# A change to a kernel

A Trainium2 kernel in raw Bass. Each change is traced through the code before it is run; then its result is given, and at the end why.

## The inputs

From the reference program:

~~~python
kernel_name = 'mk_audio_tower_d1_tok_audfeat512_r4_f71301'
~~~

The reference program's inputs, by name, type and shape:

~~~text
x: float32 [64, 750, 64]
L0_tok_weight: float32 [128, 192]
L0_tok_bias: float32 [1, 128]
L0_attn_f_in_proj: float32 [512, 128]
L0_attn_f_conv_w: float32 [256, 4]
L0_attn_f_conv_b: float32 [256]
L0_attn_f_x_proj: float32 [40, 256]
L0_attn_f_dt_w: float32 [256, 8]
L0_attn_f_dt_b: float32 [256]
L0_attn_f_A_log: float32 [256, 16]
L0_attn_f_Dv: float32 [256]
L0_attn_f_out_proj: float32 [128, 256]
L0_attn_b_in_proj: float32 [512, 128]
L0_attn_b_conv_w: float32 [256, 4]
L0_attn_b_conv_b: float32 [256]
L0_attn_b_x_proj: float32 [40, 256]
L0_attn_b_dt_w: float32 [256, 8]
L0_attn_b_dt_b: float32 [256]
L0_attn_b_A_log: float32 [256, 16]
L0_attn_b_Dv: float32 [256]
L0_attn_b_out_proj: float32 [128, 256]
L0_attn_ln_g: float32 [128]
L0_attn_ln_b: float32 [128]
L0_ffn_W: float32 [7, 160, 160]
L0_ffn_b: float32 [7, 160]
~~~

## The kernel

This version passes the check below. Parts that the changes do not touch are left out, as marked.

~~~python
from contextlib import ExitStack
import concourse.bass as bass
from concourse import mybir
F32 = mybir.dt.float32
BF16 = mybir.dt.bfloat16
ALU = mybir.AluOpType
ACT = mybir.ActivationFunctionType
SEQS, T, DM = 64, 250, 128
K2 = 96
DI, NS, RANK = 256, 16, 8
TAPS = 4
SC = 2
TC = SC * T
NCH = SEQS // SC
PHASES = 2 * NCH
TP, NT = 125, 4
PAD = TAPS - 1
TW = T + 2 * PAD
# ... lines 19 to 44 stand in the diff
    found = []
    for r in sorted(table):
        for phase, at in ((m, k), (m + 1, k - UNITS)):
            done = 0
            for step, count in table[r]:
                if step == at and phase < PHASES:
                    found += [(phase, r, n) for n in range(done, done + count)]
                done += count
    return found
# ... lines 54 to 64 left out
def w_count(table, m, r):
    return m * len(table) + sorted(table).index(r) + 1
def b_products(n):
# ... lines 68 to 92 stand in the diff
    return JOB[j] + 1
def drained_at(*j):
    return JOB[j] // 2 + 1
def audio_tower_kernel(nc, x_t, tok_w, tok_b, dirs, ln_g, ln_b, eye, eye3, minus_eye, out):
    with ExitStack() as ctx:
        def sb(name, shape, dt=F32):
            return ctx.enter_context(nc.sbuf_tensor(name, shape, dt))
        def sem(name):
            return ctx.enter_context(nc.semaphore(name))
        tokw = sb("tokw", [K2 + 1, 2, DM])
        lng = sb("lng", [TP, DM])
        lnb = sb("lnb", [TP, DM])
        ident = sb("ident", [128, 128])
        eyes = sb("eyes", [K2, 32])
# ... lines 107 to 113 stand in the diff
        dtw = sb("dtw", [XR, 2, DI])
        dtb = sb("dtb", [128, 2, 2])
        a_neg = sb("a_neg", [128, 2, 2, NS])
        dskip = sb("dskip", [128, 2, 2])
        skipw = sb("skipw", [128, 2, 2, 128])
# ... lines 119 to 127 stand in the diff
        minus_mean = sb("minus_mean", [TP, 3, NT])
        vareps = sb("vareps", [TP, 3, NT])
        rstd = sb("rstd", [TP, 3, NT])
        shift = sb("shift", [TP, 3, NT])
        gain = sb("gain", [TP, NT])
        xc = [sb(f"xc{j}", [128, 2, TC]) for j in range(3)]
        gate = [sb(f"gate{j}", [128, 2, TC]) for j in range(3)]
        delta = [sb(f"delta{j}", [128, 2, TC]) for j in range(2)]
        u = [sb(f"u{j}", [128, 2, TC]) for j in range(2)]
        ut = [sb(f"ut{j}", [TP, NT, DI]) for j in range(2)]
        bt = [sb(f"bt{j}", [TP, NT, NS]) for j in range(2)]
        w = [sb(f"w{j}", [TP, 2, NT, DI]) for j in range(WRING)]
        parts = [sb(f"parts{j}", [K2, TC], BF16) for j in range(2)]
        c_all = sb("c_all", [128, CRING, 2, TC])
        cwb = c_all[:].rearrange("p j n t -> p (j n t)")[:, 0:2 * TAPS * DI].rearrange("p (d k e) -> p d k e", d=2, k=TAPS)
# ... lines 143 to 150 stand in the diff
        g_ps = [ctx.enter_context(nc.psum_tensor(f"g_ps{j}", [128, 2 * BANK], F32)) for j in range(2)]
        y_ps = [ctx.enter_context(nc.psum_tensor(f"y_ps{j}", [128, BANK], F32)) for j in range(2)]
        m_ps = [ctx.enter_context(nc.psum_tensor(f"m_ps{j}", [128, BANK], F32)) for j in range(2)]
        loaded = sem("loaded")
        setup_dve = sem("setup_dve")
        setup_act = sem("setup_act")
        setup_pool = sem("setup_pool")
        x_loaded = sem("x_loaded")
        c_written = sem("c_written")
        c_ready = [sem(f"c_ready{j}") for j in range(CRING)]
        job_filled = sem("job_filled")
        drained = [sem(f"drained{j}") for j in range(2)]
        ln_step = [sem(f"ln_step{n}") for n in range(3)]
# ... lines 164 to 170 stand in the diff
        b_filled = sem("b_filled")
        dbx_ready = sem("dbx_ready")
        da_ready = sem("da_ready")
        scanned = sem("scanned")
        hc_ready = sem("hc_ready")
        summed = sem("summed")
        yt_ready = sem("yt_ready")
        s_ready = sem("s_ready")
        q_ready = sem("q_ready")
        h1_step = sem("h1_step")
        h1_ready = sem("h1_ready")
        out_ready = sem("out_ready")
        out_stored = sem("out_stored")
# ... lines 184 to 198 stand in the diff
        def _(sp):
            sp.dma_start(xin[0:K2], x_v[0]).then_inc(x_loaded, 16)
            for dst, src in loads:
                sp.dma_start(dst, src).then_inc(loaded, 16)
            def fetch(c):
                sp.wait_ge(job_filled, filled_at("tokens", c - 1, 0))
                sp.dma_start(xin[0:K2], x_v[c]).then_inc(x_loaded, 16)
# ... lines 206 to 208 left out
            def write_c(m):
                wait_drained(sp, "xproj", m, 0)
                if m > 1:
                    sp.wait_ge(hc_ready, UNITS * (m - 1))
                sp.dma_start(c_rows[m % 2], dbl[NS:2 * NS, :]).then_inc(c_written, 16)
            def spread_c(pair):
                m, r = divmod(pair, PAIRS)
                if r == 0:
                    sp.wait_ge(c_written, 16 * (m + 1))
                if pair >= CRING:
                    sp.wait_ge(hc_ready, 2 * (pair - CRING) + 2)
                rows = c_rows[m % 2][2 * r:2 * r + 2, :]
# ... lines 221 to 226 stand in the diff
            for m in range(PHASES):
                i, d = divmod(m, 2)
                for k in range(UNITS):
                    if k == STORE and d == 1 and i > 0:
                        store(i - 1)
                    if k == XPROJ + 1 and m + 1 < PHASES:
                        write_c(m + 1)
# ... lines 234 to 241 stand in the diff
        def _(pe):
            pe.wait_ge(loaded, LOADED)
            def bank(*j):
                if JOB[j] >= 2:
                    pe.wait_ge(drained[bank_of(*j)], drained_at(*j) - 1)
                return m_ps[bank_of(*j)]
            def turned(dst, src, rows, first=True, last=True):
                return pe.matmul(dst, src, ident[0:rows, 0:rows], start=first, stop=last, is_transpose=True,
                                 skip_group_check=True)
            def tokens(c):
                pe.wait_ge(x_loaded, 16 * (c + 1))
                m = bank("tokens", c, 0)
                for j in range(NT):
                    for half_k in range(2):
                        rows = K2 + half_k
                        mm = pe.matmul(m[0:TP, j * DM:(j + 1) * DM], xin[0:rows, half_k, j * TP:(j + 1) * TP],
                                       tokw[0:rows, half_k, :], start=half_k == 0, stop=half_k == 1)
                mm.then_inc(job_filled, 1)
            def turn(c):
                pe.wait_ge(z_ready, c + 1)
                m = bank("turn", c, 0)
                for j in range(NT):
                    mm = pe.transpose(m[:, j * TP:(j + 1) * TP], z[c % 3][:, j, :], ident[0:TP, 0:TP])
                mm.then_inc(job_filled, 1)
            def columns(m):
                return m[:, 0:TC].rearrange("p (s t) -> p s t", s=SC)
            def conv(p, db, part):
                d = p % 2
                if part == 0:
                    wait_drained(pe, "turn", p // 2, 0)
                m = bank("conv", p, db)
                for k in range(2 * part, 2 * part + 2):
                    moving = zt[:, :, k:k + T] if d == 0 else zt[:, :, TW - 1 - k:TW - 1 - k - T:-1]
                    mm = pe.matmul(columns(m), convw[d][:, k, db * 128:(db + 1) * 128], moving,
                                   start=k == 0, stop=k == TAPS - 1)
                if part == 1:
                    mm.then_inc(job_filled, 1)
            def gates(p, db):
# ... lines 280 to 286 stand in the diff
                for db in range(2):
                    wait_drained(pe, "conv", p, db)
                    mm = pe.matmul(m[0:XR, 0:TC], xpw[:, p % 2, db, :], xc[p % 3][:, db, :],
                                   start=db == 0, stop=db == 1)
                mm.then_inc(job_filled, 1)
            def split(p, n):
                m = bank("split", p, n)
                pe.matmul(m[0:K2, 0:TC], minus[:, n - 1, :], parts[p % 2][:], start=False, stop=True,
                          skip_group_check=True).then_inc(job_filled, 1)
            def dt_proj(p, db):
                wait_drained(pe, "xproj", p, 0)
                m = bank("dt", p, db)
                pe.matmul(m[:, 0:TC], dtw[DT0:XR, p % 2, db * 128:(db + 1) * 128], dbl[DT0:XR, :],
                          start=True, stop=True).then_inc(job_filled, 1)
            def turn_b(p):
                wait_drained(pe, "xproj", p, 0)
                m = bank("bt", p, 0)
                for j in range(NT):
                    mm = turned(m[0:TP, j * NS:(j + 1) * NS], dbl[0:NS, j * TP:(j + 1) * TP], NS)
                mm.then_inc(job_filled, 1)
            def turn_u(p, db):
                pe.wait_ge(u_ready, 2 * p + db + 1)
                m = bank("ut", p, db)
                for j in range(NT):
                    mm = turned(m[0:TP, j * 128:(j + 1) * 128], u[p % 2][:, db, j * TP:(j + 1) * TP], 128)
                mm.then_inc(job_filled, 1)
            def y_back(p, db):
                m = bank("y", p, db)
                pe.matmul(m[:, 0:TC], skipw[:, p % 2, db, :], xc[p % 3][:, db, :], start=True, stop=False,
                          skip_group_check=True)
                pe.wait_ge(yt_ready, 2 * p + db + 1)
                for j in range(NT):
                    mm = turned(m[:, j * TP:(j + 1) * TP], yts[db][:, j * 128:(j + 1) * 128], TP, first=False,
                                last=j == NT - 1)
                mm.then_inc(job_filled, 1)
            def out_proj(c, part):
                for n in range(4):
                    wait_drained(pe, "y", 2 * c + n // 2, n % 2)
                m = bank("tail", c, part)
                for j in range(2):
                    at = (2 * part + j) * TP
                    for n in range(4):
                        mm = pe.matmul(m[0:TP, j * DM:(j + 1) * DM], yg[n // 2][:, n % 2, at:at + TP],
                                       outw[:, n // 2, n % 2, :], start=n == 0, stop=n == 3)
                mm.then_inc(job_filled, 1)
            def fill_g(n):
                p, k = divmod(n, UNITS)
                r, db = divmod(k, 2)
                if n >= 2:
                    pe.wait_ge(scanned, n - 1)
                g = g_ps[n % 2]
                if r in TURNED:
                    if r in W_ACT:
                        pe.wait_ge(w_act, w_count(W_ACT, p, r))
                    else:
                        pe.wait_ge(w_pool, w_count(W_POOL, p, r))
# ... lines 343 to 362 stand in the diff
                r, db = divmod(k, 2)
                if r == 0 and p > 0:
                    pe.wait_ge(yt_ready, 2 * (p - 1) + db + 1)
# ... lines 366 to 372 stand in the diff
            tokens(0)
            turn(0)
            for db in range(2):
                conv(0, db, 0)
                conv(0, db, 1)
# ... lines 378 to 388 stand in the diff
            for m in range(PHASES):
                i, d = divmod(m, 2)
                front, more = m + 1 < PHASES, d == 0 and i + 1 < NCH
                for k in range(UNITS):
# ... lines 393 to 400 stand in the diff
                        if k == GATES:
                            gates(m + 1, 0)
# ... lines 403 to 429 stand in the diff
                add_up(n)
            y_back(PHASES - 1, 0)
            y_back(PHASES - 1, 1)
            out_proj(NCH - 1, 0)
            out_proj(NCH - 1, 1)
        @block.scalar
        def _(act):
            act.wait_ge(loaded, LOADED)
            act.activation(a_neg[:], a_neg[:], ACT.Exp).then_inc(setup_act, 1)
            def bank(*j):
# ... lines 440 to 456 stand in the diff
                m = bank("turn", c, 0)
                act.activation(zt[:, :, PAD:PAD + T], m[:, 0:TC].rearrange("p (s t) -> p s t", s=SC),
                               ACT.Copy).then_inc(drained[bank_of("turn", c, 0)], 1)
            def silus(p):
# ... lines 461 to 464 left out
                for db in range(2):
                    m = bank("conv", p, db)
                    act.activation(xc[p % 3][:, db, :], m[:, 0:TC], ACT.Silu,
                                   bias=convb[:, d, db:db + 1]).then_inc(drained[bank_of("conv", p, db)], 1)
            def gates(p, db):
# ... lines 470 to 472 left out
                act.activation(gate[p % 3][:, db, :], m[:, 0:TC],
                               ACT.Silu).then_inc(drained[bank_of("gate", p, db)], 1)
            def xproj(p):
                if p > 0:
                    act.wait_ge(job_filled, filled_at("bt", p - 1, 0))
                    act.wait_ge(c_written, 16 * p)
                if p > 1:
                    act.wait_ge(b_filled, UNITS * (p - 1))
                m = bank("xproj", p, 0)
                act.activation(dbl[:], m[0:XR, 0:TC], ACT.Copy)
                act.activation(parts[p % 2][:], m[0:K2, 0:TC],
                               ACT.Copy).then_inc(drained[bank_of("xproj", p, 0)], 1)
            def split(p, n):
                m = bank("split", p, n)
                act.activation(parts[p % 2][:], m[0:K2, 0:TC], ACT.Copy).then_inc(drained[bank_of("split", p, n)], 1)
            def softplus(p, db):
# ... lines 489 to 491 left out
                act.activation(delta[p % 2][:, db, :], m[:, 0:TC], ACT.Softplus,
                               bias=dtb[:, p % 2, db:db + 1]).then_inc(drained[bank_of("dt", p, db)], 1)
            def bt_copy(p):
                if p > 1 and W_POOL:
                    act.wait_ge(w_pool, len(W_POOL) * (p - 1))
                m = bank("bt", p, 0)
                act.activation(bt[p % 2][:].rearrange("p j n -> p (j n)"), m[0:TP, 0:NT * NS],
                               ACT.Copy).then_inc(drained[bank_of("bt", p, 0)], 1)
# ... lines 500 to 504 left out
            def make_w(p, r, n):
                e, j = divmod(n, NT)
                if n == 0:
                    wait_drained(act, "bt", p, 0)
                    wait_drained(act, "ut", p, 1)
                    if w_index(p, r) >= WRING:
                        q, v = divmod(w_index(p, r) - WRING, len(TURNED))
                        act.wait_ge(b_filled, UNITS * q + 2 * TURNED[v] + 2)
                op = act.activation(w[w_index(p, r) % WRING][:, e, j, :], ut[p % 2][:, j, :], ACT.Copy,
                                    scale=bt[p % 2][:, j, 2 * r + e:2 * r + e + 1])
                if n == 2 * NT - 1:
                    op.then_inc(w_act, 1)
            def yt_copy(p, db):
                act.wait_ge(summed, UNITS * p + UNITS - 1 + db)
                if p > 0:
                    act.wait_ge(job_filled, filled_at("y", p - 1, db))
                act.activation(yts[db][:], y_ps[db][0:TP, :], ACT.Copy).then_inc(yt_ready, 1)
            def out_half(c, part):
                if c > 0:
                    act.wait_ge(out_ready, c)
                m = bank("tail", c, part)
                act.activation(s[:, 2 * part:2 * part + 2, :].rearrange("p j n -> p (j n)"), m[0:TP, 0:2 * DM],
                               ACT.Copy, scale=0.5).then_inc(drained[bank_of("tail", c, part)], 1)
# ... lines 528 to 544 left out
            def decay(n):
                p, k = divmod(n, UNITS)
                r, db = divmod(k, 2)
                if r == 0:
                    wait_drained(act, "dt", p, db)
                if n >= RING:
# ... lines 551 to 557 stand in the diff
            tokens(0)
            norm_z(0)
            zt_copy(0)
            silus(0)
# ... lines 562 to 576 stand in the diff
                make_w(*op)
            for m in range(PHASES):
                i, d = divmod(m, 2)
                front, more = m + 1 < PHASES, d == 0 and i + 1 < NCH
                for k in range(UNITS):
# ... lines 582 to 593 stand in the diff
                            gates(m + 1, 0)
                            gates(m + 1, 1)
# ... lines 596 to 623 stand in the diff
                        if k == NORM_OUT:
                            norm_out(i - 1)
            yt_copy(PHASES - 1, 0)
            yt_copy(PHASES - 1, 1)
            out_half(NCH - 1, 0)
            out_half(NCH - 1, 1)
# ... lines 630 to 632 left out
        def _(pool):
            pool.memset(half[:], -0.5).then_inc(setup_pool, 1)
            pool.wait_ge(loaded, LOADED)
            def spread(row):
                return row[:].unsqueeze(1).broadcast_to([TP, NT, DM])
            def power(n, c):
                pool.wait_ge(ln_step[n], 2 * c + 2)
                pool.tensor_scalar(minus_mean[:, n, :], meanvar[:, n, :, 0], -1.0, None, ALU.mult)
                pool.tensor_scalar(vareps[:, n, :], meanvar[:, n, :, 1], EPS, None, ALU.add).then_inc(ln_pow[n], 1)
                pool.wait_ge(ln_pow[n], 2 * c + 1)
                pool.tensor_tensor(rstd[:, n, :], vareps[:, n, :], half[:], ALU.pow).then_inc(ln_pow[n], 1)
                pool.wait_ge(ln_pow[n], 2 * c + 2)
                if n == 2:
# ... lines 646 to 654 stand in the diff
                    pool.wait_ge(dbx_ready, b_products(UNITS * (p - 1) - 1))
                    pool.wait_ge(job_filled, filled_at("ut", p - 2, db))
                pool.tensor_tensor(u[p % 2][:, db, :], delta[p % 2][:, db, :], xc[p % 3][:, db, :],
                                   ALU.mult).then_inc(u_ready, 1)
            def make_w(p, r, n):
                e, j = divmod(n, NT)
                if n == 0:
                    wait_drained(pool, "bt", p, 0)
                    wait_drained(pool, "ut", p, 0)
                    wait_drained(pool, "ut", p, 1)
                    if w_index(p, r) >= WRING:
                        q, v = divmod(w_index(p, r) - WRING, len(TURNED))
                        pool.wait_ge(b_filled, UNITS * q + 2 * TURNED[v] + 2)
                op = pool.tensor_scalar(w[w_index(p, r) % WRING][:, e, j, :], ut[p % 2][:, j, :],
                                        bt[p % 2][:, j, 2 * r + e:2 * r + e + 1], None, ALU.mult)
                if n == 2 * NT - 1:
                    op.then_inc(w_pool, 1)
            def times_c(n):
# ... lines 673 to 680 stand in the diff
                pool.tensor_tensor(s[:], s[:], z[c % 3][:], ALU.add).then_inc(s_ready, 1)
# ... lines 682 to 692 stand in the diff
                make_w(*op)
            for m in range(PHASES):
                i, d = divmod(m, 2)
                front, more = m + 1 < PHASES, d == 0 and i + 1 < NCH
                for k in range(UNITS):
# ... lines 698 to 700 left out
                    for op in w_ops(W_POOL, m, k):
                        make_w(*op)
                    if front and k == U0:
# ... lines 704 to 717 stand in the diff
                        if d == 1 and k == POW_OUT:
                            power(2, i - 1)
            times_c(TOTAL - 1)
            add_z(NCH - 1)
            power(1, NCH - 1)
            residual(NCH - 1)
            power(2, NCH - 1)
        @block.vector
        def _(dve):
# ... lines 727 to 739 stand in the diff
                                      ALU.mult).then_inc(setup_dve, 1)
            dve.wait_ge(setup_act, 1)
            dve.tensor_scalar(a_neg[:], a_neg[:], -1.0, None, ALU.mult).then_inc(setup_dve, 1)
            def statistics(n, src, c):
                for j in range(NT):
                    op = dve.bn_stats(stats[:, n, j, :], src[:, j, :])
                op.then_inc(ln_step[n], 1)
                dve.wait_ge(ln_step[n], 2 * c + 1)
                for j in range(NT):
                    op = dve.bn_aggr(meanvar[:, n, j, :], stats[:, n, j, :])
                op.then_inc(ln_step[n], 1)
            def times_b(n):
                p, k = divmod(n, UNITS)
# ... lines 753 to 759 stand in the diff
                p, k = divmod(n, UNITS)
                dve.wait_ge(da_ready, n + 1)
                if n >= HRING:
                    dve.wait_ge(summed, n - (HRING - 1))
                if k // 2 in TURNED:
# ... lines 765 to 773 stand in the diff
                dve.wait_ge(job_filled, filled_at("y", p, db))
                if p > 1:
                    dve.wait_ge(job_filled, filled_at("tail", p // 2 - 1, 1))
                dst = yg[d][:, db, :].rearrange("p (s t) -> p s t", s=SC)
                dst = dst if d == 0 else dst[:, :, ::-1]
                y = m_ps[bank_of("y", p, db)][:, 0:TC]
                dve.tensor_tensor(dst, gate[p % 3][:, db, :].rearrange("p (s t) -> p s t", s=SC),
# ... lines 781 to 802 stand in the diff
                        statistics(1, s, i - 1)
                    if i > 0 and d == 1 and k == STATS_OUT:
                        dve.wait_ge(h1_ready, i)
# ... lines 806 to 810 left out
            for n, ready in ((1, s_ready), (2, h1_ready)):
                dve.wait_ge(ready, NCH)
                dve.wait_ge((q_ready, out_ready)[n - 1], NCH - 1)
                statistics(n, s, NCH - 1)
def kernel(x, L0_tok_weight, L0_tok_bias, L0_attn_ln_g, L0_attn_ln_b, L0_ffn_W, L0_ffn_b, **attn):
# ... lines 816 to 825 left out
    tokens = np.asarray(x).reshape(SEQS * T, 2 * K2)
# ... lines 827 to 851 left out
~~~

## The check

Each version is built for the chip and then run in the instruction-level simulator with its race detector on. The run must end, and the outputs must be finite and agree with the reference within bounds. A version can fail by a data race, a semaphore race, a deadlock, NaN or inf, wrong values, a read of memory that it has not written, or a refusal by the build. The simulator fills memory that was never written with NaN and refuses most reads of bytes that still belong to an earlier tile.

## Change 1, to the kernel above

~~~diff
--- before.py
+++ after.py
@@ -19,26 +19,25 @@
 PAIRS = NS // 2
 UNITS = 2 * PAIRS
 TOTAL = PHASES * UNITS
-UC = 2 * TC
-RING = 4
-HRING = 6
+RING = 5
+HRING = 5
 CRING = 3
-WRING = 2
+WRING = 3
 XR = 3 * 2 * NS + RANK
 DT0 = 3 * 2 * NS
 BANK = 512
-EDGE = BANK
+UC = BANK + TC
 EPS = 1e-5
 EXP_SET = 6
 SOFTPLUS_SET = 24
-DA_AHEAD = 2
+DA_AHEAD = 3
 LAG = 3
-CONV, GATES, XPROJ, SPLIT1, SPLIT2, U0, U1, Y_BACK, BT, UT0, UT1 = 0, 4, 5, 6, 7, 7, 8, 8, 9, 10, 11
-TOKENS, TAIL_AT, TURN = 0, 12, 13
-STATS_Z, TAKE_H0, POW_Z, NORM_Z = 2, 3, 5, 8
-ADD_Z, STATS_Q, POW_Q, NORM_Q = 13, 14, 15, 1
-RESIDUAL, STATS_OUT, POW_OUT, NORM_OUT, STORE = 3, 5, 6, 8, 10
-W_ACT = {1: [(-3, 2), (-2, 2), (-1, 2), (0, 2)], 3: [(1, 2), (2, 2), (3, 2), (5, 2)], 5: [(6, 2), (7, 2), (8, 2), (9, 2)], 7: [(9, 2), (10, 2), (11, 2), (12, 2)]}
+CONV, GATES, XPROJ, BT, SPLIT1, Y0, SPLIT2, Y1, DT, U0, U1, UT0, UT1 = 0, 4, 5, 6, 6, 6, 7, 8, 9, 11, 12, 13, 14
+TURN, TAIL0, TAIL1, TOKENS = 10, 11, 14, 15
+STATS_Z, POW_Z, NORM_Z = 1, 3, 8
+ADD_Z, STATS_Q, POW_Q, NORM_Q = 0, 1, 3, 5
+RESIDUAL, STATS_OUT, POW_OUT, NORM_OUT, STORE = 6, 8, 9, 11, 12
+W_ACT = {2: [(-2, 4), (-1, 4)], 4: [(0, 2), (1, 2), (2, 2), (3, 2)], 6: [(6, 3), (7, 3), (8, 2)], 7: [(10, 2), (11, 3), (12, 3)]}
 W_POOL = {}
 TURNED = sorted(list(W_ACT) + list(W_POOL))
 def w_ops(table, m, k):
@@ -68,25 +67,27 @@
     m, k = divmod(n, UNITS)
     here = [j for j in range(k + 1) if j // 2 not in TURNED]
     return m * 2 * (PAIRS - len(TURNED)) + len(here)
-def front_jobs(m):
-    return ([("conv", m, 0), ("conv", m, 1), ("gate", m, 0), ("gate", m, 1), ("xproj", m, 0),
-             ("dt", m, 0), ("split", m, 1), ("dt", m, 1), ("split", m, 2)],
-            [("bt", m, 0), ("ut", m, 0), ("ut", m, 1)])
+def front_jobs(m, y=()):
+    return ([("conv", m, 0), ("conv", m, 1), ("gate", m, 0), ("gate", m, 1), ("xproj", m, 0), ("bt", m, 0),
+             ("split", m, 1), *y[:1], ("split", m, 2), *y[1:], ("dt", m, 0), ("dt", m, 1)],
+            [("ut", m, 0), ("ut", m, 1)])
 def all_jobs():
-    early, late_ones = front_jobs(0)
-    jobs = [("tokens", 0, 0), ("turn", 0, 0)] + early + late_ones
+    early, ends = front_jobs(0, [("tokens", 1, 0), None])
+    jobs = [("tokens", 0, 0), ("turn", 0, 0)] + early + ends
     for m in range(PHASES):
         i, d = divmod(m, 2)
-        early, late_ones = front_jobs(m + 1) if m + 1 < PHASES else ([], [])
-        more = d == 0 and i + 1 < NCH
-        jobs += [("tokens", i + 1, 0)] if more else []
+        if m + 1 < PHASES:
+            early, ends = front_jobs(m + 1, [("y", m - 1, 0), ("y", m - 1, 1)] if m > 0 else [None, None])
+        else:
+            early, ends = [("y", m - 1, 0), ("y", m - 1, 1)], []
         jobs += early
-        jobs += [("y", m - 1, 0), ("y", m - 1, 1)] if m > 0 else []
-        jobs += late_ones
-        jobs += [("tail", i - 1, 0), ("tail", i - 1, 1)] if d == 0 and i > 0 else []
-        jobs += [("turn", i + 1, 0)] if more else []
+        jobs += [("turn", i + 1, 0)] if d == 0 and i + 1 < NCH else []
+        jobs += [("tail", i - 1, 0)] if d == 0 and i > 0 else []
+        jobs += ends
+        jobs += [("tail", i - 1, 1)] if d == 0 and i > 0 else []
+        jobs += [("tokens", i + 2, 0)] if d == 1 and i + 2 < NCH else []
     return jobs + [("y", PHASES - 1, 0), ("y", PHASES - 1, 1), ("tail", NCH - 1, 0), ("tail", NCH - 1, 1)]
-JOB = {j: n for n, j in enumerate(all_jobs())}
+JOB = {j: n for n, j in enumerate(all_jobs()) if j is not None}
 def bank_of(*j):
     return JOB[j] % 2
 def filled_at(*j):
@@ -107,7 +108,7 @@
         minus32 = sb("minus32", [K2, 2, K2])
         pick = sb("pick", [K2, NS, 128], BF16)
         minus = sb("minus", [K2, 2, K2], BF16)
-        inw = [sb(f"inw{d}", [128, 2 * DI]) for d in range(2)]
+        inw = [sb(f"inw{d}", [128, DI]) for d in range(2)]
         convw = [sb(f"convw{d}", [128, TAPS, DI]) for d in range(2)]
         convb = sb("convb", [128, 2, 2])
         xpw = sb("xpw", [128, 2, 2, XR])
@@ -119,9 +120,8 @@
         outw = sb("outw", [128, 2, 2, DM])
         half = sb("half", [TP, NT])
         xin = sb("xin", [K2 + 1, 2, TC])
-        h0 = sb("h0", [TP, NT, DM])
+        h0 = [sb(f"h0{j}", [TP, NT, DM]) for j in range(3)]
         z = [sb(f"z{j}", [TP, NT, DM]) for j in range(3)]
-        h0b = [sb(f"h0b{j}", [TP, NT, DM]) for j in range(3)]
         zt = sb("zt", [128, SC, TW])
         stats = sb("stats", [TP, 3, NT, 6])
         meanvar = sb("meanvar", [TP, 3, NT, 2])
@@ -143,8 +143,8 @@
         yts = [sb(f"yts{db}", [TP, NT * 128]) for db in range(2)]
         yg = [sb(f"yg{d}", [128, 2, TC]) for d in range(2)]
         dbl = sb("dbl", [XR, TC])
-        da = [sb(f"da{j}", [128, 2, SC, T]) for j in range(RING)]
-        h = [sb(f"hc{j}", [128, 2, TC]) for j in range(HRING)]
+        da = [sb(f"da{j}", [128, UC]) for j in range(RING)]
+        h = [sb(f"hc{j}", [128, 2 * BANK]) for j in range(HRING)]
         s = sb("s", [TP, NT, DM])
         out_sb = sb("out_sb", [TP, NT, DM])
         c_rows = [nc.dram_tensor(f"c_rows{j}", (NS, TC), F32, kind="Internal").ap() for j in range(2)]
@@ -164,7 +164,6 @@
         ln_pow = [sem(f"ln_pow{n}") for n in range(3)]
         ln_ready = [sem(f"ln_ready{n}") for n in range(3)]
         z_ready = sem("z_ready")
-        h0b_taken = sem("h0b_taken")
         u_ready = sem("u_ready")
         w_act = sem("w_act")
         w_pool = sem("w_pool")
@@ -184,15 +183,20 @@
         block = ctx.enter_context(nc.Block())
         out_v = out.rearrange("(c j p) n -> c p j n", j=NT, p=TP)
         x_v = x_t.rearrange("h p (c t) -> c p h t", t=TC)
+        xiw = [h[d][:, 0:DI] for d in range(2)]
         loads = [(tokw[0:K2], tok_w.rearrange("h p n -> p h n")), (tokw[K2:K2 + 1, 1, :], tok_b),
                  (lng[:], ln_g.partition_broadcast(TP)), (lnb[:], ln_b.partition_broadcast(TP)),
                  (ident[:], eye), (eyes[:], eye3), (minus32[:], minus_eye)]
         for d, (in_w, conv_w, conv_b, xproj_w, dt_w, dt_b, a_log, d_skip, out_w) in enumerate(dirs):
-            loads += [(inw[d][:], in_w), (cwb[:, d], conv_w.partition_broadcast(128)), (convb[:, d], conv_b),
+            loads += [(xiw[d], in_w[:, 0:DI]), (inw[d][:], in_w[:, DI:2 * DI]), (cwb[:, d], conv_w.partition_broadcast(128)), (convb[:, d], conv_b),
                       (xpw[:, d], xproj_w), (dtw[DT0:XR, d], dt_w), (dtb[:, d], dt_b), (a_neg[:, d], a_log),
                       (dskip[:, d], d_skip), (outw[:, d], out_w)]
         LOADED = 16 * len(loads)
-        SETUP_DVE = 1 + RING + 1 + 2 + 2 * TAPS + 1 + 4
+        SETUP_DVE = 1 + RING + 2 + 1 + 2 + 2 * TAPS + 1 + 4
+        def states(tile):
+            return tile[:, 0:TC], tile[:, BANK:UC]
+        def paired(tile):
+            return tile[:, 0:2 * BANK].rearrange("p (n t) -> p n t", n=2)[:, :, 0:TC]
         def wait_drained(eng, *j):
             eng.wait_ge(drained[bank_of(*j)], drained_at(*j))
         @block.sync
@@ -221,6 +225,7 @@
                 sp.dma_start(c_all[:, pair % CRING], rows.partition_broadcast(128)).then_inc(c_ready[pair % CRING], 16)
             fetch(1)
             write_c(0)
+            fetch(2)
             sp.wait_ge(setup_dve, SETUP_DVE)
             for pair in range(CRING):
                 spread_c(pair)
@@ -234,8 +239,8 @@
                     pair = (UNITS * m + k - 3) // 2 + CRING
                     if k % 2 == 1 and CRING <= pair < PHASES * PAIRS:
                         spread_c(pair)
-                    if k == TOKENS + 2 and d == 0 and i + 2 < NCH:
-                        fetch(i + 2)
+                    if k == UNITS - 1 and d == 1 and i + 3 < NCH:
+                        fetch(i + 3)
             store(NCH - 1)
             sp.wait_ge(out_stored, 16 * NCH)
         @block.tensor
@@ -280,7 +285,7 @@
                 d = p % 2
                 m = bank("gate", p, db)
                 moving = zt[:, :, PAD:PAD + T] if d == 0 else zt[:, :, PAD + T - 1:PAD - 1:-1]
-                pe.matmul(columns(m), inw[d][:, DI + db * 128:DI + (db + 1) * 128], moving,
+                pe.matmul(columns(m), inw[d][:, db * 128:(db + 1) * 128], moving,
                           start=True, stop=True).then_inc(job_filled, 1)
             def xproj(p):
                 m = bank("xproj", p, 0)
@@ -343,20 +348,14 @@
                     src = w[w_index(p, r) % WRING]
                     for e in range(2):
                         for j in range(NT):
-                            at = e * TC + j * TP
-                            cut = EDGE - at if at < EDGE < at + TP else TP
-                            tile = src[:, e, j, db * 128:(db + 1) * 128]
-                            for c0, c1 in ((0, cut), (cut, TP)) if cut < TP else ((0, TP),):
-                                mm = pe.matmul(g[:, at + c0:at + c1], tile, ident[0:TP, c0:c1], start=True, stop=True,
-                                               is_transpose=cut == TP, skip_group_check=True)
+                            at = e * BANK + j * TP
+                            mm = turned(g[:, at:at + TP], src[:, e, j, db * 128:(db + 1) * 128], TP)
                     mm.then_inc(b_filled, 1)
                 else:
                     if k <= 1:
                         wait_drained(pe, "split", p, 2)
                     pe.matmul(g[:, 0:TC], pick[:, 2 * r, :], parts[p % 2][:], start=True, stop=True)
-                    pe.matmul(g[:, TC:EDGE], pick[:, 2 * r + 1, :], parts[p % 2][:, 0:EDGE - TC],
-                              start=True, stop=True)
-                    pe.matmul(g[:, EDGE:UC], pick[:, 2 * r + 1, :], parts[p % 2][:, EDGE - TC:TC],
+                    pe.matmul(g[:, BANK:UC], pick[:, 2 * r + 1, :], parts[p % 2][:],
                               start=True, stop=True).then_inc(b_filled, 1)
             def add_up(n):
                 p, k = divmod(n, UNITS)
@@ -366,7 +365,7 @@
                 pe.wait_ge(hc_ready, n + 1)
                 for e in range(2):
                     for j in range(NT):
-                        mm = turned(y_ps[db][0:TP, j * 128:(j + 1) * 128], h[n % HRING][:, e, j * TP:(j + 1) * TP], 128,
+                        mm = turned(y_ps[db][0:TP, j * 128:(j + 1) * 128], states(h[n % HRING])[e][:, j * TP:(j + 1) * TP], 128,
                                     first=r == 0 and e == 0 and j == 0, last=r == PAIRS - 1 and e == 1)
                 mm.then_inc(summed, 1)
             pe.wait_ge(setup_dve, SETUP_DVE)
@@ -378,11 +377,12 @@
             gates(0, 0)
             gates(0, 1)
             xproj(0)
+            turn_b(0)
+            split(0, 1)
+            tokens(1)
+            split(0, 2)
             dt_proj(0, 0)
-            split(0, 1)
             dt_proj(0, 1)
-            split(0, 2)
-            turn_b(0)
             turn_u(0, 0)
             turn_u(0, 1)
             fill_g(0)
@@ -393,8 +393,6 @@
                     n = UNITS * m + k
                     if n + 1 < TOTAL:
                         fill_g(n + 1)
-                    if more and k == TOKENS:
-                        tokens(i + 1)
                     if front:
                         if CONV <= k < CONV + 4:
                             conv(m + 1, (k - CONV) // 2, (k - CONV) % 2)
@@ -403,27 +401,32 @@
                             gates(m + 1, 1)
                         if k == XPROJ:
                             xproj(m + 1)
-                        if k == SPLIT1:
-                            dt_proj(m + 1, 0)
-                            split(m + 1, 1)
-                            dt_proj(m + 1, 1)
-                        if k == SPLIT2:
-                            split(m + 1, 2)
-                    if m > 0 and k == Y_BACK:
-                        y_back(m - 1, 0)
-                        y_back(m - 1, 1)
-                    if front:
                         if k == BT:
                             turn_b(m + 1)
+                        if k == SPLIT1:
+                            split(m + 1, 1)
+                    if m > 0 and k == Y0:
+                        y_back(m - 1, 0)
+                    if front and k == SPLIT2:
+                        split(m + 1, 2)
+                    if m > 0 and k == Y1:
+                        y_back(m - 1, 1)
+                    if front and k == DT:
+                        dt_proj(m + 1, 0)
+                        dt_proj(m + 1, 1)
+                    if more and k == TURN:
+                        turn(i + 1)
+                    if d == 0 and i > 0 and k == TAIL0:
+                        out_proj(i - 1, 0)
+                    if front:
                         if k == UT0:
                             turn_u(m + 1, 0)
                         if k == UT1:
                             turn_u(m + 1, 1)
-                    if d == 0 and i > 0 and k == TAIL_AT:
-                        out_proj(i - 1, 0)
+                    if d == 0 and i > 0 and k == TAIL1:
                         out_proj(i - 1, 1)
-                    if more and k == TURN:
-                        turn(i + 1)
+                    if d == 1 and i + 2 < NCH and k == TOKENS:
+                        tokens(i + 2)
                     if n >= LAG:
                         add_up(n - LAG)
             for n in range(TOTAL - LAG, TOTAL):
@@ -440,17 +443,18 @@
                 act.wait_ge(job_filled, filled_at(*j))
                 return m_ps[bank_of(*j)]
             def tokens(c):
-                if c > 0:
-                    act.wait_ge(h0b_taken, c)
+                if c >= 3:
+                    act.wait_ge(h1_ready, c - 2)
                 m = bank("tokens", c, 0)
-                act.activation(h0[:].rearrange("p j n -> p (j n)"), m[0:TP, :],
+                act.activation(h0[c % 3][:].rearrange("p j n -> p (j n)"), m[0:TP, :],
                                ACT.Copy).then_inc(drained[bank_of("tokens", c, 0)], 1)
             def norm_z(c):
                 act.wait_ge(ln_ready[0], c + 1)
                 if c >= 3:
                     act.wait_ge(s_ready, c - 2)
                 for j in range(NT):
-                    op = act.activation(z[c % 3][:, j, :], h0[:, j, :], ACT.Identity, bias=shift[:, 0, j:j + 1],
+                    op = act.activation(z[c % 3][:, j, :], h0[c % 3][:, j, :], ACT.Identity,
+                                        bias=shift[:, 0, j:j + 1],
                                         scale=rstd[:, 0, j:j + 1])
                 op.then_inc(z_ready, 1)
             def zt_copy(c):
@@ -551,7 +555,7 @@
                     act.wait_ge(scanned, n - (RING - 1))
                 steps = delta[p % 2][:, db, :].rearrange("p (s t) -> p s t", s=SC)[:, :, 1:T]
                 for j in range(2):
-                    op = act.activation(da[n % RING][:, j, :, 1:T], steps, ACT.Exp,
+                    op = act.activation(states(da[n % RING])[j].rearrange("p (s t) -> p s t", s=SC)[:, :, 1:T], steps, ACT.Exp,
                                         scale=a_neg[:, p % 2, db, 2 * r + j:2 * r + j + 1])
                 op.then_inc(da_ready, 1)
             act.wait_ge(setup_dve, SETUP_DVE)
@@ -562,15 +566,16 @@
             gates(0, 0)
             gates(0, 1)
             xproj(0)
+            bt_copy(0)
+            split(0, 1)
+            tokens(1)
+            split(0, 2)
             load_set(SOFTPLUS_SET)
             softplus(0, 0)
-            split(0, 1)
             softplus(0, 1)
-            split(0, 2)
             load_set(EXP_SET)
             for n in range(DA_AHEAD):
                 decay(n)
-            bt_copy(0)
             ut_copy(0, 0)
             ut_copy(0, 1)
             for op in w_before(W_ACT):
@@ -582,12 +587,10 @@
                     n = UNITS * m + k
                     if n + DA_AHEAD < TOTAL:
                         decay(n + DA_AHEAD)
-                    if more and k == TOKENS:
-                        tokens(i + 1)
+                    for op in w_ops(W_ACT, m, k):
+                        make_w(*op)
                     if m > 0 and k in (LAG - 1, LAG):
                         yt_copy(m - 1, k - LAG + 1)
-                    for op in w_ops(W_ACT, m, k):
-                        make_w(*op)
                     if front:
                         if k == GATES:
                             silus(m + 1)
@@ -596,28 +599,32 @@
                             load_set(EXP_SET)
                         if k == XPROJ:
                             xproj(m + 1)
+                        if k == BT:
+                            bt_copy(m + 1)
                         if k == SPLIT1:
+                            split(m + 1, 1)
+                        if k == SPLIT2:
+                            split(m + 1, 2)
+                        if k == DT:
                             load_set(SOFTPLUS_SET)
                             softplus(m + 1, 0)
-                            split(m + 1, 1)
                             softplus(m + 1, 1)
                             load_set(EXP_SET)
-                        if k == SPLIT2:
-                            split(m + 1, 2)
                     if more and k == NORM_Z:
                         norm_z(i + 1)
+                    if more and k == TURN:
+                        zt_copy(i + 1)
+                    if d == 0 and i > 0 and k == TAIL0:
+                        out_half(i - 1, 0)
                     if front:
-                        if k == BT:
-                            bt_copy(m + 1)
                         if k == UT0:
                             ut_copy(m + 1, 0)
                         if k == UT1:
                             ut_copy(m + 1, 1)
-                    if d == 0 and i > 0 and k == TAIL_AT:
-                        out_half(i - 1, 0)
+                    if d == 0 and i > 0 and k == TAIL1:
                         out_half(i - 1, 1)
-                    if more and k == TURN:
-                        zt_copy(i + 1)
+                    if d == 1 and i + 2 < NCH and k == TOKENS:
+                        tokens(i + 2)
                     if d == 1 and i > 0:
                         if k == NORM_Q:
                             norm_q(i - 1)
@@ -646,9 +653,6 @@
                     pool.tensor_scalar(gain[:], rstd[:, n, :], 1.0, None, ALU.add)
                 pool.tensor_tensor(shift[:, n, :], minus_mean[:, n, :], rstd[:, n, :],
                                    ALU.mult).then_inc(ln_ready[n], 1)
-            def take_h0(c):
-                wait_drained(pool, "tokens", c, 0)
-                pool.tensor_tensor(h0b[c % 3][:], h0[:], spread(lnb), ALU.add).then_inc(h0b_taken, 1)
             def make_u(p, db):
                 wait_drained(pool, "dt", p, db)
                 if p > 1:
@@ -673,8 +677,8 @@
                 pair = n // 2
                 pool.wait_ge(c_ready[pair % CRING], 16 * (pair // CRING + 1))
                 pool.wait_ge(scanned, n + 1)
-                pool.tensor_tensor(h[n % HRING][:], h[n % HRING][:], c_all[:, pair % CRING],
-                                   ALU.mult).then_inc(hc_ready, 1)
+                hc = paired(h[n % HRING])
+                pool.tensor_tensor(hc, hc, c_all[:, pair % CRING], ALU.mult).then_inc(hc_ready, 1)
             def add_z(c):
                 wait_drained(pool, "tail", c, 0)
                 wait_drained(pool, "tail", c, 1)
@@ -682,11 +686,12 @@
             def residual(c):
                 pool.wait_ge(q_ready, c + 1)
                 pool.tensor_tensor(s[:], s[:], spread(lng), ALU.mult).then_inc(h1_step, 1)
-                pool.wait_ge(h1_step, c + 1)
-                pool.tensor_tensor(s[:], s[:], h0b[c % 3][:], ALU.add).then_inc(h1_ready, 1)
+                pool.wait_ge(h1_step, 2 * c + 1)
+                pool.tensor_tensor(s[:], s[:], spread(lnb), ALU.add).then_inc(h1_step, 1)
+                pool.wait_ge(h1_step, 2 * c + 2)
+                pool.tensor_tensor(s[:], s[:], h0[c % 3][:], ALU.add).then_inc(h1_ready, 1)
             pool.wait_ge(setup_pool, 1)
             power(0, 0)
-            take_h0(0)
             make_u(0, 0)
             make_u(0, 1)
             for op in w_before(W_POOL):
@@ -704,14 +709,12 @@
                         make_u(m + 1, 0)
                     if front and k == U1:
                         make_u(m + 1, 1)
-                    if more and k == TAKE_H0:
-                        take_h0(i + 1)
                     if more and k == POW_Z:
                         power(0, i + 1)
                     if i > 0:
-                        if d == 0 and k == ADD_Z:
+                        if d == 1 and k == ADD_Z:
                             add_z(i - 1)
-                        if d == 0 and k == POW_Q:
+                        if d == 1 and k == POW_Q:
                             power(1, i - 1)
                         if d == 1 and k == RESIDUAL:
                             residual(i - 1)
@@ -727,13 +730,15 @@
             dve.memset(zt[:], 0.0).then_inc(setup_dve, 1)
             for j in range(RING):
                 dve.memset(da[j][:], 0.0).then_inc(setup_dve, 1)
+            for j in range(2):
+                dve.memset(g_ps[j][:, TC:BANK], 0.0).then_inc(setup_dve, 1)
             dve.memset(xin[K2:K2 + 1, :, :], 1.0).then_inc(setup_dve, 1)
             dve.wait_ge(loaded, LOADED)
             dve.tensor_copy(pick[:], eyes[:, 0:NS].unsqueeze(2).broadcast_to([K2, NS, 128])).then_inc(setup_dve, 1)
             dve.tensor_copy(minus[:], minus32[:]).then_inc(setup_dve, 1)
             for d in range(2):
                 for k in range(TAPS):
-                    dve.tensor_tensor(convw[d][:, k, :], inw[d][:, 0:DI], cwb[:, d, k, :],
+                    dve.tensor_tensor(convw[d][:, k, :], xiw[d], cwb[:, d, k, :],
                                       ALU.mult).then_inc(setup_dve, 1)
                 for db in range(2):
                     dve.tensor_scalar(skipw[:, d, db, :], ident[:], dskip[:, d, db:db + 1], None,
@@ -753,7 +758,7 @@
                 r, db = divmod(k, 2)
                 dve.wait_ge(u_ready, 2 * p + db + 1)
                 dve.wait_ge(b_filled, n + 1)
-                g = g_ps[n % 2][:, 0:UC].rearrange("p (n t) -> p n t", n=2)
+                g = paired(g_ps[n % 2])
                 dve.tensor_tensor(g, u[p % 2][:, db, :].unsqueeze(1).broadcast_to([128, 2, TC]), g,
                                   ALU.mult).then_inc(dbx_ready, 1)
             def scan(n):
@@ -765,9 +770,8 @@
                     dve.wait_ge(b_filled, n + 1)
                 else:
                     dve.wait_ge(dbx_ready, b_products(n))
-                dve.tensor_tensor_scan(h[n % HRING][:].rearrange("p n t -> p (n t)"),
-                                       da[n % RING][:].rearrange("p n s t -> p (n s t)"),
-                                       g_ps[n % 2][:, 0:UC], 0.0, ALU.mult, ALU.add).then_inc(scanned, 1)
+                dve.tensor_tensor_scan(h[n % HRING][:, 0:UC], da[n % RING][:], g_ps[n % 2][:, 0:UC], 0.0,
+                                       ALU.mult, ALU.add).then_inc(scanned, 1)
             def gated(p, db):
                 d = p % 2
                 wait_drained(dve, "gate", p, db)
@@ -781,22 +785,22 @@
                                   y.rearrange("p (s t) -> p s t", s=SC),
                                   ALU.mult).then_inc(drained[bank_of("y", p, db)], 1)
             wait_drained(dve, "tokens", 0, 0)
-            statistics(0, h0, 0)
+            statistics(0, h0[0], 0)
             for m in range(PHASES):
                 i, d = divmod(m, 2)
                 more = d == 0 and i + 1 < NCH
                 for k in range(UNITS):
                     n = UNITS * m + k
-                    if m > 0 and k in (Y_BACK + 1, Y_BACK + 2):
-                        gated(m - 1, k - Y_BACK - 1)
+                    if m > 0 and k in (Y0 + 1, Y1 + 1):
+                        gated(m - 1, 0 if k == Y0 + 1 else 1)
                     if (k // 2) not in TURNED:
                         times_b(n)
                     scan(n)
                     if more and k == STATS_Z:
                         wait_drained(dve, "tokens", i + 1, 0)
                         dve.wait_ge(z_ready, i + 1)
-                        statistics(0, h0, i + 1)
-                    if i > 0 and d == 0 and k == STATS_Q:
+                        statistics(0, h0[(i + 1) % 3], i + 1)
+                    if i > 0 and d == 1 and k == STATS_Q:
                         dve.wait_ge(s_ready, i)
                         if i > 1:
                             dve.wait_ge(q_ready, i - 1)
~~~

### Trace

1. The diff in order.
- Constants: RING 4→5, HRING 6→5, WRING 2→3, UC = 1012, DA_AHEAD 3, a new slot schedule and a new W_ACT.
- `front_jobs`/`all_jobs`/`JOB`: new job order with `None` entries; touches `m_ps` banks, `job_filled` and `drained`.
- Buffers: `inw` halved, `h0` becomes three tiles, `h0b` removed, `da` [128,1012], `h` [128,1024]; `h0b_taken` removed.
- `xiw` = views of `h[0]`, `h[1]`; `loads` and SETUP_DVE grow; `states` and `paired` are added.
- SP: `fetch(2)` in the preamble, later fetches at k = 15.
- PE: gate weights re-indexed, `fill_g` writes each state at a bank start, `add_up` via `states`, new preamble and loop order.
- ACT: `h0[c % 3]`, decay through `states`, new order with `make_w` early.
- Pool: no `take_h0`, `paired` in `times_c`, `residual` in three ops.
- DVE: memset of the PSUM gap, `convw` from `xiw`, scan over UC, shifted gated/statistics slots.

2. Space. Bytes per partition change by: `inw` −2048, h0/h0b −2048, `da` 16000→20240, `h` 24000→20480, `w` +8192. The net is +4816. Adding every printed tile gives: up to `gain` 45232; `xc` and `gate` 24000 (69232); `delta` and `u` 16000 (85232); `ut`, `bt` 8704 (93936); `w` 24576 (118512); `parts`, `c_all` 14000 (132512); `yts`, `yg`, `dbl` 14096 (146608); `da`, `h` 40720 (187328); `s`, `out_sb` 4096 (191424). The Trainium skill's SBUF page gives about 208 KiB usable, 212992 bytes. It fits, so no refusal for space.

3. SETUP_DVE. The increments are zt 1, da 5, g_ps 2, xin 1, pick and minus 2, convw 8, skipw 4, a_neg 1: 24. The constant is 1+5+2+1+2+8+1+4 = 24. Closed.

4. Is the gap defined for the scan? It reads `g_ps[:, 0:1012]`. Columns 500..511 come from `dve.memset(g_ps[j][:, TC:BANK], 0.0)`, an fp32 PSUM write that is legal for VectorE; PE writes 0:500 and 512:1012 only, after waiting on SETUP_DVE. `da` is memset whole, and decay writes only 1:T of each sequence, so column 512 has factor 0 and resets the state. `paired` reads 0:500 of each 512, all scanned. The gap is defined.

5. `xiw` in `h[0]` and `h[1]`: the DMAs are covered by `dve.wait_ge(loaded, LOADED)`; the DVE products into `convw` precede scan(0) on the same queue, and scan(0) further waits `da_ready`, which ACT raises only after SETUP_DVE. DVE is strict FIFO, and those reads increment `setup_dve` at completion. No overlap.

6. Rings. scan(n) waits `summed` ≥ n−4, which is add_up(n−5), the previous user of h[n%5]. decay(n) waits `scanned` ≥ n−4, the previous user of da[n%5]. Both match.

7. Job numbers for the preamble. `early, ends = front_jobs(0, [("tokens", 1, 0), None])`. The splice `*y[:1]` gives tokens 1 and `*y[1:]` gives `None`. The list is: tokens0 0, turn0 1, conv 2 and 3, gate 4 and 5, xproj 6, bt 7, split1 8, tokens1 9, split2 10, None 11, dt0 12, dt1 13, ut0 14, ut1 15. `{j: n for n, j in enumerate(all_jobs()) if j is not None}` drops the key but `enumerate` still spends number 11. The gap keeps xproj, split1 and split2 on bank 0 and leaves dt0 on bank 0 and dt1 on bank 1.

8. Does something increment for number 11? `drained_at` is `JOB[j] // 2 + 1` and `filled_at` is `JOB[j] + 1`, so each value supposes one drain and one fill per number. The PE preamble is printed without a gap: `split(0, 1)`, `tokens(1)`, `split(0, 2)`, `dt_proj(0, 0)`, `dt_proj(0, 1)`. Nothing stands for 11. The ACT preamble likewise goes `tokens(1)`, `split(0, 2)`, `load_set(SOFTPLUS_SET)`, `softplus(0, 0)`.

9. Counts up to that place. tokens(1) on PE, job 9, waits drained[1] ≥ 4: turn0, conv1, gate1, bt supply 4. It also needs x_loaded 32, from `fetch(1)`, which waits filled 1. split2, job 10, waits drained[0] ≥ 5: tokens0, conv0, gate0, xproj, split1. dt0, job 12, waits drained[0] ≥ 6: those plus split2. All are met. job_filled is then 11 real fills after split2, and 12 after dt0.

10. dt1, job 13, bank 1: `pe.wait_ge(drained[bank_of(*j)], drained_at(*j) - 1)` is drained[1] ≥ 7−1 = 6. The real odd drains before it are turn0, conv1, gate1, bt, tokens1: 5. PE stops. Could a later drain on bank 1 supply the sixth? The next odd jobs are dt1 itself and ut1, both filled by PE behind this wait. A DVE `gated` waits for a y job that PE also issues later.

11. ACT side: softplus(0,0) is the drain of dt0. The body of `softplus` before the activation is left out; by the helper `act.wait_ge(job_filled, filled_at(*j))` it would wait for 13, with only 12 fills present, so ACT would stop as well. Even if ACT passed, dt0's drain goes to bank 0, so step 10 does not depend on this.

12. SP: `fetch(2)` waits filled_at tokens1 = 10, met. DVE waits in scan(0)/times_b for `u_ready` or `da_ready`, Pool for dt drains. All remain behind PE, so the machine halts.

13. A second place, ACT loop. W_ACT r = 2 starts at step −2, so k = 14 for phase m+1. There `make_w` is now issued before `if k == UT1: ut_copy(m + 1, 1)` with UT1 = 14. With n = 0 it runs `wait_drained(act, "ut", p, 1)`, a drain only that later ut_copy on the same ACT queue gives. With m = 0 this would be a self-wait, unless an unseen drain overshot. It is reached later than step 10.

14. Remaining places. W_ACT totals 8 for each r (4+4, 2·4, 3+3+2, 2+3+3). `residual` raises `h1_step` twice per c and waits 2c+1 and 2c+2, consistent. `tokens(c)` for c ≥ 3 waits `h1_ready` ≥ c−2, the last reader of h0[c%3]; consistent.

15. Weighing. The certain and earliest fault is step 10: number 11 is counted in the expected values but never filled or drained, so PE waits for a sixth drain of bank 1 that only work behind it can give. It holds on every schedule, in the preamble. Step 13 is a further deadlock behind it. Up to that wait no unordered access or undefined read was found. The forecast is a deadlock.

Verdict before the run: it deadlocks (chance of passing: 3 in 100).

### Result

The version deadlocked.

~~~text
DeadlockException: Deadlock detected!
simulate(): machine quiescent with 22 timeline(s) still parked — deadlock:
  core 0 I-1549: parked on SemWait { wait: SyncWait { sync_type: semaphore, id: 111, ant_name: Some("drained1"), wait_mode: sem_ge_imm, wait_value: Some(6), wait_reg: None }, receive_overhead_ns: 29 }
  core 0 I-23148: parked on SemWait { wait: SyncWait { sync_type: semaphore, id: 109, ant_name: Some("job_filled"), wait_mode: sem_ge_imm, wait_value: Some(13), wait_reg: None }, receive_overhead_ns: 8 }
[cut]
~~~

## Trying a fix

Steps 10 and 11 found it: PE parks on `drained1` at 6, ACT on `job_filled` at 13. Counts must rank real jobs; keeping `None` positions preserves the split banks, including phase 1's gaps. Step 13's ACT self-wait is mended by starting r = 2 at step -1, after `ut_copy`.

~~~diff
--- before.py
+++ after.py
@@ -38,5 +38,5 @@
 ADD_Z, STATS_Q, POW_Q, NORM_Q = 0, 1, 3, 5
 RESIDUAL, STATS_OUT, POW_OUT, NORM_OUT, STORE = 6, 8, 9, 11, 12
-W_ACT = {2: [(-2, 4), (-1, 4)], 4: [(0, 2), (1, 2), (2, 2), (3, 2)], 6: [(6, 3), (7, 3), (8, 2)], 7: [(10, 2), (11, 3), (12, 3)]}
+W_ACT = {2: [(-1, 4), (0, 4)], 4: [(0, 2), (1, 2), (2, 2), (3, 2)], 6: [(6, 3), (7, 3), (8, 2)], 7: [(10, 2), (11, 3), (12, 3)]}
 W_POOL = {}
 TURNED = sorted(list(W_ACT) + list(W_POOL))
@@ -92,7 +92,7 @@
     return JOB[j] % 2
 def filled_at(*j):
-    return JOB[j] + 1
+    return sum(n <= JOB[j] for n in JOB.values())
 def drained_at(*j):
-    return JOB[j] // 2 + 1
+    return sum(n <= JOB[j] for n in JOB.values() if n % 2 == JOB[j] % 2)
 def audio_tower_kernel(nc, x_t, tok_w, tok_b, dirs, ln_g, ln_b, eye, eye3, minus_eye, out):
     with ExitStack() as ctx:
~~~

Job dt1 now waits for five drains of bank 1, all issued before it, and dt0 for twelve fills. The parity of every job stays, so both splits still meet xproj's bank. The r = 2 tile is complete at step 0, before `fill_g` needs it at step 3, and still ahead of r = 4. No tile grows. The remaining risk lies in left-out guards of buffers whose use moved, which the first deadlock may have hidden. Chance of passing: 84 in 100.

The patched version passed the check.

The run confirms that the version with all three edits ends with outputs within bounds; it was not run on a chip. The rank counts cure the fault and leave order and banks as the change set them. The move of r = 2 to step -1 puts its first `make_w` of phase m + 1 behind `ut_copy(m + 1, 1)`. Standing behind that copy gives up no overlap, since the first `make_w` already waits for the drain of that job. No run tested that edit alone, so step 13's self-wait rests on the code, and there on the body of `ut_copy`, which is left out.

## Why change 1 failed

A position in the list may choose a bank, but a semaphore threshold has to count real events. `enumerate` spends a number on `None`, while `JOB[j] + 1` and `JOB[j] // 2 + 1` assume one fill per number and one drain per pair of numbers. Before the change every position was a real job, so the two uses agreed. By the code, the PE queue waits for a value that only work behind it could supply, so a chip would hang too.

The trace in hindsight. The forecast was right, by the true cause. Step 10 decided it, after 7 and 8. Step 7 has one false clause: "The gap keeps xproj, split1 and split2 on bank 0". Their numbers 6, 8 and 10 precede the gap at 11; the tokens entry at 9 puts split 2 on 10, and the gap moves only what follows. Step 11 rested on the left-out start of `softplus`; the message's `job_filled` wait settles it. Step 13's self-wait, which no run showed, follows from the printed order and waits if the left-out body of `ut_copy` holds the drain of its job, as its name and place suggest. The patched version lacks it, since r = 2 now starts in slot 15, after the `ut_copy` of slot 14. The sums of 191424 bytes and 24 increments recount correctly.

To carry over. When a change adds placeholders to a list whose positions become bank numbers and semaphore thresholds, check that each threshold counts only positions with a real fill or drain on its semaphore, by counting real increments up to the first wait past the gap on each semaphore. Here the first PE wait past the gap, that of dt0 on bank 0, was met, and the one on bank 1 was not.
